# A change to a kernel

A Trainium2 kernel in raw Bass. Each change is traced through the code before it is run; then its result is given, and at the end why.

## The inputs

From the reference program:

~~~python
kernel_name = 'mk_seq_preln_d1_jaxref_r8_a2981b'
_drawn_inputs = setup_inputs
def setup_inputs(seed: int=0):
    np.random.seed(seed)
    _w = jnp.asarray
    def _L0_attn_setup():
        import jax, jax.numpy as jnp
        import numpy as np
        D_K, D_MODEL, NUM_HEADS = (64, 128, 16)
        def _xavier(key, shape):
            fan_in, fan_out = (shape[-2], shape[-1])
            limit = float(np.sqrt(6.0 / (fan_in + fan_out)))
            return jax.random.uniform(key, shape, jnp.float32, -limit, limit)
        key = jax.random.key(seed)
        kx, kq, kk, kv, ko = jax.random.split(key, 5)
        x = jax.random.normal(kx, (2, 256, D_MODEL), dtype=jnp.float32)
        w_q = _xavier(kq, (NUM_HEADS, D_MODEL, D_K))
        w_k = _xavier(kk, (NUM_HEADS, D_MODEL, D_K))
        w_v = _xavier(kv, (NUM_HEADS, D_MODEL, D_K))
        w_o = _xavier(ko, (NUM_HEADS * D_K, D_MODEL))
        return {'x': x, 'w_q': w_q, 'w_k': w_k, 'w_v': w_v, 'w_o': w_o}
    _L0_attn_in = _L0_attn_setup()
    def _L0_ffn_setup():
        import math
        import jax, jax.numpy as jnp
        import numpy as np
        B, S, D, F, E = (8, 256, 128, 512, 8)
        CAPACITY_FACTOR = 1.0
        key = jax.random.key(seed)
        k1, k2, k3, k4 = jax.random.split(key, 4)
        x = jax.random.normal(k1, (B, S, D), dtype=jnp.float32)
        Wr = jax.random.normal(k2, (D, E), dtype=jnp.float32) * (1.0 / math.sqrt(D))
        W1 = jax.random.normal(k3, (E, D, F), dtype=jnp.float32) * (1.0 / math.sqrt(D))
        W2 = jax.random.normal(k4, (E, F, D), dtype=jnp.float32) * (1.0 / math.sqrt(F))
        return {'x': x, 'Wr': Wr, 'W1': W1, 'W2': W2}
    _L0_ffn_in = _L0_ffn_setup()
    _d = {'L0_attn_x': _L0_attn_in['x'], 'L0_attn_w_q': _L0_attn_in['w_q'], 'L0_attn_w_k': _L0_attn_in['w_k'], 'L0_attn_w_v': _L0_attn_in['w_v'], 'L0_attn_w_o': _L0_attn_in['w_o'], 'L0_ffn_Wr': _L0_ffn_in['Wr'], 'L0_ffn_W1': _L0_ffn_in['W1'], 'L0_ffn_W2': _L0_ffn_in['W2']}
    _x0 = _d['L0_attn_x']
    _d['L0_attn_x'] = jax.random.normal(jax.random.fold_in(jax.random.key(seed), 1), (4, 1024, 128), dtype=_x0.dtype)
    del _x0
    return _d
def setup_inputs(seed=0):
    import zlib
    import numpy as np
    out = dict(_drawn_inputs(seed))
    spreads = {}
    factors = {}
    for name, (base, spread) in spreads.items():
        noise = np.random.default_rng([zlib.crc32(name.encode()), seed]).standard_normal(out[name].shape)
        drawn = base * np.exp(spread * noise) if base else spread * noise
        out[name] = jnp.asarray(drawn.astype(out[name].dtype))
    for name, factor in factors.items():
        out[name] = (out[name] * factor).astype(out[name].dtype)
    return out
~~~

## The kernel

This version passes the check below. Parts that the changes do not touch are left out, as marked.

~~~python
from contextlib import ExitStack
import concourse.bass as bass
from concourse import mybir
F32 = mybir.dt.float32
F32R = mybir.dt.float32r
I32 = mybir.dt.int32
U32 = mybir.dt.uint32
BF16 = mybir.dt.bfloat16
ALU = mybir.AluOpType
ACT = mybir.ActivationFunctionType
AX_X = mybir.AxisListType.X
P = 128
HALF = 512
EPS = 1e-5
QK_AT = {0: 0, 1: 1, 3: 2, 5: 3}
V_AT = {7: 0, 8: 1}
SUM_AT = {10: 0, 12: 1}
WO_AT = {17: 0, 21: 1}
C_AT = {23: 0, 29: 1}
RECIP_AT = {11 + n: divmod(n, 4) for n in range(8)}
MAX_AT = {4: 1, 5: 1, 6: 1, 7: 2, 8: 2, 9: 2, 10: 1, **{u: 1 for u in range(11, 19)},
          19: 2, 20: 1, 21: 2, 22: 1, 23: 2, 24: 1, 25: 2, 26: 1, 27: 2}
UNITS = 32
def max_units(u):
    first = sum(n for v, n in MAX_AT.items() if v < u)
    return range(first, first + MAX_AT.get(u, 0))
def block_kernel(nc, x_in, w_q, w_k, w_v, w_o, w_r, w_1, w_2, out):
    B, S, D = x_in.shape
    H, _, DK = w_q.shape
    E, _, F = w_1.shape
    T = B * S
    TT = T // P
    QT = S // P
    KT = S // P
    PAIRS = B * H // 2
    HP = H // 2
    CAP = -(-T // E)
    FC = F // P
    ST = CAP // P
    SCALE = 1.0 / float(DK) ** 0.5
    NB = 8
    KB = DK + NB
    RING = 4
    assert D == P and 2 * DK == P and 2 * HALF == S and QT == NB and CAP == HALF and PAIRS % 2 == 0
    assert sum(MAX_AT.values()) == UNITS == 4 * KT
    x_t = x_in.rearrange("b (n p) d -> b p n d", p=P)
    out_t = out.rearrange("b (n p) d -> b p n d", p=P)
    wq_d = w_q.rearrange("h d k -> d h k")
# ... lines 49 to 51 left out
    slots_d = nc.dram_tensor("tokens_by_slot", (E * CAP + T, D), F32, kind="Internal").ap()
    made_d = nc.dram_tensor("outputs_by_slot", (E * CAP, D), F32, kind="Internal").ap()
    with ExitStack() as ctx:
        def sb(name, shape, dt=F32):
            return ctx.enter_context(nc.sbuf_tensor(name, shape, dt))
        def sem(name):
            return ctx.enter_context(nc.semaphore(name))
# ... lines 59 to 73 left out
        with ExitStack() as later:
            def sb_later(name, shape):
                return later.enter_context(nc.sbuf_tensor(name, shape, F32))
# ... lines 77 to 82 left out
        kA = [[sb(f"kA{i}{p}", [P, S], F32R) for p in range(2)] for i in range(2)]
        qA = [[sb(f"qA{i}{p}", [P, S], F32R) for p in range(2)] for i in range(2)]
        kB = [[sb(f"kB{i}{p}", [KB, S], F32R) for p in range(2)] for i in range(2)]
        qB = [[sb(f"qB{i}{p}", [KB, S], F32R) for p in range(2)] for i in range(2)]
# ... lines 87 to 90 left out
        V = [sb(f"V{i}", [P, KT * P]) for i in range(2)]
# ... lines 92 to 99 left out
        def P_tile(kt, p, half):
            at = ((kt % RING) * 2 + p) * S + half * HALF
            return ring[:, at:at + HALF]
        ps_s = [ctx.enter_context(nc.psum_tensor(f"ps_s{i}", [P, HALF], F32)) for i in range(2)]
        ps_m = [ctx.enter_context(nc.psum_tensor(f"ps_m{i}", [P, HALF], F32)) for i in range(2)]
        ps_z = [ctx.enter_context(nc.psum_tensor(f"ps_z{i}", [P, HALF], F32)) for i in range(2)]
        ps_x = [ctx.enter_context(nc.psum_tensor(f"ps_x{i}", [P, HALF], F32)) for i in range(2)]
# ... lines 107 to 120 left out
        hT_ready = sem("hT_ready")
        qk_done = sem("qk_done")
        qk_cast = sem("qk_cast")
        qk_low = sem("qk_low")
        v_done = sem("v_done")
        v_copied = sem("v_copied")
        m_done = sem("m_done")
# ... lines 128 to 130 left out
        c_placed = sem("c_placed")
        scores_ready = sem("scores_ready")
        exp_done = sem("exp_done")
# ... lines 134 to 137 left out
        recip_done = sem("recip_done")
        z_ready = sem("z_ready")
        wo_done = sem("wo_done")
        wo_added = sem("wo_added")
# ... lines 142 to 164 left out
        def h_tok(b):
            return ring[:, b * S:(b + 1) * S]
        h2T = ring[:, T:2 * T]
        square = ring[:, T:T + S]
        yg = ring[:, T:2 * T]
        block = ctx.enter_context(nc.Block())
        PAIR_LOOP = (PAIRS - 2) // 2
        @block.sync
        def _(sp):
            for b in range(B):
                sp.dma_start(x2[:, b * S:(b + 1) * S].rearrange("p (n d) -> p n d", d=D),
                             x_t[b]).then_inc(x_loaded[b], 16)
            sp.dma_start(wr[:, :], w_r).then_inc(wr_loaded, 16)
            def load_weights(j, par):
                hp, b = j % HP, j // HP
                view = wst[par][:, 0:4 * DK].rearrange("p (h t k) -> p h t k", h=2, t=2)
                sp.wait_ge(hT_ready, 2 * b + 2)
                sp.dma_start(view[:, :, 0, :], wq_d[:, bass.ds(2 * hp, 2), :]).then_inc(w_loaded[par], 16)
                sp.dma_start(view[:, :, 1, :], wk_d[:, bass.ds(2 * hp, 2), :]).then_inc(w_loaded[par], 16)
                sp.dma_start(wst[par][:, 4 * DK:6 * DK].rearrange("p (h k) -> p h k", h=2),
                             wv_d[:, bass.ds(2 * hp, 2), :]).then_inc(w_loaded[par], 16)
                sp.dma_start(hTs[par][:, :], hT[:, bass.ds(b * S, S)]).then_inc(w_loaded[par], 16)
            def load_wo(j, par):
                sp.dma_start(wo[par][:, :].rearrange("p (o d) -> p o d", o=1),
                             wo_d[:, bass.ds(j % HP, 1), :]).then_inc(wo_loaded[par], 16)
            def loads(j, par):
                sp.wait_ge(v_done, 2 * j - 2)
                load_weights(j, par)
                sp.wait_ge(wo_done, 2 * j - 2)
                load_wo(j, par)
            for j in range(2):
                load_weights(j, j)
                load_wo(j, j)
            sp.wait_ge(dve_consts, 4)
            for n in range(E * CAP // S):
                sp.dma_start(slots_d[n * S:(n + 1) * S, :].rearrange("(p n) d -> p (n d)", p=P),
                             zeros[:, :]).then_inc(zeroed, 16)
            with sp.Fori(0, PAIR_LOOP) as i:
                for q in range(2):
                    loads(2 * i + 2 + q, q)
            sp.wait_ge(scores_ready, UNITS * PAIRS)
            sp.dma_start(w1_sb[:, :].rearrange("p (e f) -> p e f", e=E),
                         w_1.rearrange("e d f -> d e f")).then_inc(w1_loaded, 16)
            for c in range(FC):
                sp.dma_start(w2_sb[:, c * E * D:(c + 1) * E * D].rearrange("p (e d) -> p e d", e=E),
                             w_2.rearrange("e (c p) d -> c p e d", p=P)[c]).then_inc(w2_loaded, 16)
            def store_made(e):
                sp.wait_ge(ye_copied, e + 1)
                sp.dma_start(made_d[e * CAP:(e + 1) * CAP, :].rearrange("(n p) d -> p n d", p=P),
                             ye[e % 2][:, :].rearrange("p (n d) -> p n d", d=D)).then_inc(ye_stored[e % 2], 16)
            sp.wait_ge(scattered, 16 * TT)
            for e in range(E):
                if e >= 2:
                    sp.wait_ge(xe_turned, e - 1)
                sp.dma_start(xe[e % 2][:, :].rearrange("p (n d) -> p n d", d=D),
                             slots_d[e * CAP:(e + 1) * CAP, :].rearrange("(n p) d -> p n d", p=P)
                             ).then_inc(xe_loaded[e % 2], 16)
                if e >= 2:
                    store_made(e - 2)
            store_made(E - 2)
            store_made(E - 1)
            for b in range(B):
                sp.wait_ge(out_ready, QT * (b + 1))
                sp.dma_start(out_t[b], x2[:, b * S:(b + 1) * S].rearrange("p (n d) -> p n d", d=D)
                             ).then_inc(stored, 16)
            sp.wait_ge(stored, 16 * B)
        @block.gpsimd
        def _(pool):
            pool.wait_ge(dve_consts, 3)
            pool.affine_select(out=ident[:, :], in_=ident[:, :], compare_op=ALU.is_equal, fill=0.0,
                               base=0, pattern=[[-1, P]], channel_multiplier=1).then_inc(consts, 1)
            pool.affine_select(out=rowmask[:, :].rearrange("p (t q) -> p t q", q=P),
                               in_=rowmask[:, :].rearrange("p (t q) -> p t q", q=P),
                               compare_op=ALU.is_equal, fill=0.0, base=-DK,
                               pattern=[[-1, NB], [0, P]], channel_multiplier=1).then_inc(consts, 1)
            pool.affine_select(out=upper[:, :], in_=upper[:, :], compare_op=ALU.is_gt, fill=0.0,
                               base=0, pattern=[[1, P]], channel_multiplier=-1).then_inc(consts, 1)
            pool.iota(token_no[:, :], pattern=[[P, TT]], base=0, channel_multiplier=1,
                      allow_small_or_imprecise_dtypes=True).then_inc(consts, 1)
            pool.iota(iota_e, pattern=[[0, TT], [1, E]], base=0, channel_multiplier=0,
                      allow_small_or_imprecise_dtypes=True).then_inc(consts, 1)
            for b in range(B):
                pool.wait_ge(h_ready, b + 1)
                pool.tensor_tensor(x2[:, b * S:(b + 1) * S], x2[:, b * S:(b + 1) * S], h_tok(b),
                                   ALU.add).then_inc(residual_ready, 1)
            def add_up(j, par):
                for kt in range(1, KT):
                    for p in range(2):
                        a = acc[par][:, p * S:(p + 1) * S]
                        n = 2 * (kt - 1) + p
                        pool.wait_ge(exp_done, UNITS * j + 4 * kt + 3 + p)
                        if kt > 1:
                            pool.wait_ge(summed, 14 * j + n - 1)
                        before = a if kt > 1 else ring[:, p * S:(p + 1) * S]
                        now = ring[:, ((kt % RING) * 2 + p) * S:((kt % RING) * 2 + p + 1) * S]
                        pool.tensor_tensor(a, before, now, ALU.add).then_inc(summed, 1)
            add_up(0, 0)
            with pool.Fori(0, PAIR_LOOP) as i:
                for q in range(2):
                    add_up(2 * i + 1 + q, (1 + q) % 2)
            add_up(PAIRS - 1, (PAIRS - 1) % 2)
            pool.wait_ge(index_ready, 1)
            pool.wait_ge(zeroed, 16 * (E * CAP // S))
            for t in range(TT):
                pool.indirect_dma_start(
                    out=slots_d, out_offset=bass.IndirectOffsetOnAxis(ap=scatter_at[:, t:t + 1].bitcast(U32), axis=0),
                    in_=ring[:, t * D:(t + 1) * D], in_offset=None,
                ).then_inc(scattered, 16)
            for n in range(2):
                pool.wait_ge(ye_stored[n], 16 * (E // 2))
            pool.wait_ge(logits_done, 1)
            for t in range(TT):
                pool.indirect_dma_start(
                    out=yg[:, t * D:(t + 1) * D], out_offset=None, in_=made_d,
                    in_offset=bass.IndirectOffsetOnAxis(ap=gather_at[:, t:t + 1].bitcast(U32), axis=0),
                ).then_inc(gathered, 16)
        @block.scalar
        def _(act):
            def squares_and_root(n):
                act.wait_ge(centred, n + 1)
                act.activation(square, h_tok(n % B), ACT.Square).then_inc(squared, 1)
                act.wait_ge(var_ready, n + 1)
                act.activation(stats[:, 3 * QT:4 * QT], stats[:, 2 * QT:3 * QT], ACT.Sqrt).then_inc(root_ready, 1)
            def copy_turned(n, into, done, turned):
                act.wait_ge(turned, n + 1)
                act.activation(into[:, n * HALF:(n + 1) * HALF], ps_x[n % 2][:, :], ACT.Copy).then_inc(done, 1)
            for b in range(B):
                squares_and_root(b)
                copy_turned(2 * b, hT, hT_ready, h_turned)
                copy_turned(2 * b + 1, hT, hT_ready, h_turned)
            def cast_qk(j, par, use):
                p, half = divmod(use, 2)
                c = slice(half * HALF, (half + 1) * HALF)
                b = ps_x[use % 2]
                act.wait_ge(qk_done, 4 * j + use + 1)
                act.activation(qA[par][p][0:DK, c], b[0:DK, :], ACT.Copy)
                act.activation(kA[par][p][DK:P, c], b[DK:P, :], ACT.Copy)
                act.activation(qA[par][p][DK:P, c], b[0:DK, :], ACT.Copy)
                act.activation(kB[par][p][0:DK, c], b[DK:P, :], ACT.Copy).then_inc(qk_cast, 1)
            def copy_v(j, par, half):
                act.wait_ge(v_done, 2 * j + half + 1)
                act.activation(V[par][:, half * HALF:(half + 1) * HALF], ps_x[half][:, :],
                               ACT.Copy).then_inc(v_copied, 1)
            def copy_z(j, half):
                act.wait_ge(pv_done, 2 * KT * (j + 1) - 1 + half)
                act.activation(zr[:, half * HALF:(half + 1) * HALF], ps_z[half][:, :], ACT.Copy).then_inc(z_copied, 1)
            def unit(j, u, first):
                kt, half, p = u // 4, (u // 2) % 2, u % 2
                if not (first and kt < RING):
                    was = kt - RING if kt >= RING else kt - RING + KT
                    back = j if kt >= RING else j - 1
                    if p == 0:
                        act.wait_ge(pv_done, 2 * KT * back + 2 * was + half + 1)
                    if half == 0:
                        act.wait_ge(summed, 14 * back + 2 * (max(was, 1) - 1) + p + 1)
                act.wait_ge(scores_ready, UNITS * j + u + 1)
                act.activation(P_tile(kt, p, half), ps_s[u % 2][:, :], ACT.Exp, scale=SCALE).then_inc(exp_done, 1)
            def pair(j, par, first=False, last=False):
                for u in range(UNITS):
                    unit(j, u, first)
                    if not last and u in QK_AT:
                        cast_qk(j + 1, 1 - par, QK_AT[u])
                    if not last and u in V_AT:
                        copy_v(j + 1, 1 - par, V_AT[u])
                    if not first and u in (2, 4):
                        copy_z(j - 1, u // 2 - 1)
            for use in range(4):
                cast_qk(0, 0, use)
            for half in range(2):
                copy_v(0, 0, half)
            act.wait_ge(residual_ready, B)
            pair(0, 0, first=True)
            with act.Fori(0, PAIR_LOOP) as i:
                for q in range(2):
                    pair(2 * i + 1 + q, (1 + q) % 2)
            pair(PAIRS - 1, (PAIRS - 1) % 2, last=True)
            for half in range(2):
                copy_z(PAIRS - 1, half)
            for b in range(B):
                squares_and_root(B + b)
            for n in range(2 * B):
                copy_turned(n, h2T, h2T_ready, h2_turned)
            act.wait_ge(shifted, 1)
            act.activation(ex, ex, ACT.Exp).then_inc(route_exp, 1)
            def copy_made(e):
                act.wait_ge(down_done, e + 1)
                if e >= 2:
                    act.wait_ge(ye_stored[e % 2], 16 * (e // 2))
                act.activation(ye[e % 2][:, :], ps_z[e % 2][:, :], ACT.Copy).then_inc(ye_copied, 1)
# ... lines 354 to 362 left out
        def _(dve):
# ... lines 364 to 374 left out
            def then(ins):
                steps[0] += 1
                ins.then_inc(chain, 1)
                dve.wait_ge(chain, steps[0])
            def stat(k):
                return stats[:, k * QT:(k + 1) * QT]
            def norm(n, b):
                x3 = x2[:, b * S:(b + 1) * S].rearrange("p (t d) -> p t d", d=D)
                h3 = h_tok(b).rearrange("p (t d) -> p t d", d=D)
                def wide(a):
                    return a.rearrange("p (t o) -> p t o", o=1).to_broadcast([P, QT, D])
                then(dve.tensor_reduce(stat(0), x3, AX_X, ALU.add))
                then(dve.tensor_scalar(stat(1), stat(0), 1.0 / D, None, ALU.mult))
                dve.tensor_tensor(h3, x3, wide(stat(1)), ALU.subtract).then_inc(centred, 1)
                dve.wait_ge(squared, n + 1)
                then(dve.tensor_reduce(stat(0), square.rearrange("p (t d) -> p t d", d=D), AX_X, ALU.add))
                dve.tensor_scalar(stat(2), stat(0), 1.0 / D, EPS, ALU.mult, ALU.add).then_inc(var_ready, 1)
                dve.wait_ge(root_ready, n + 1)
                then(dve.reciprocal(stat(4), stat(3)))
                then(dve.tensor_tensor(stat(5), stat(4), stat(4), ALU.mult))
                then(dve.tensor_tensor(stat(6), stat(5), stat(2), ALU.mult))
                then(dve.tensor_scalar(stat(5), stat(6), -0.5, 1.5, ALU.mult, ALU.add))
                then(dve.tensor_tensor(stat(7), stat(5), stat(4), ALU.mult))
                dve.tensor_tensor(h3, h3, wide(stat(7)), ALU.mult).then_inc(h_ready, 1)
            for b in range(B):
                dve.wait_ge(x_loaded[b], 16)
                norm(b, b)
            def low_qk(j, par, use):
                p, half = divmod(use, 2)
                c = slice(half * HALF, (half + 1) * HALF)
                b = ps_x[use % 2]
                dve.wait_ge(qk_cast, 4 * j + use + 1)
                dve.tensor_tensor(qB[par][p][0:DK, c], b[0:DK, :], qA[par][p][0:DK, c].bitcast(F32), ALU.subtract)
                dve.tensor_tensor(kA[par][p][0:DK, c], b[DK:P, :], kA[par][p][DK:P, c].bitcast(F32),
                                  ALU.subtract).then_inc(qk_low, 1)
            def reduce_max(j, m):
                p, qt, kh = m // 16, (m // 2) % 8, m % 2
                dve.wait_ge(m_done, UNITS * j + m + 1)
                dve.tensor_reduce(mxp[p][:, qt, kh:kh + 1], ps_m[m % 2][:, :], AX_X, ALU.max).then_inc(maxed, 1)
                if m % 16 == 15:
                    dve.wait_ge(maxed, UNITS * j + m + 1)
                    dve.tensor_reduce(mxw[p][:, DK:KB], mxp[p][:, :, :], AX_X, ALU.max).then_inc(mx_ready, 1)
            def place_max(j, par, p):
                dve.wait_ge(c_done, 2 * j + p + 1)
                rows = ps_x[p][DK:KB, 0:P].rearrange("r (o q) -> r o q", o=1).to_broadcast([NB, QT, P])
                dve.tensor_tensor(qB[par][p][DK:KB, :].rearrange("r (t q) -> r t q", q=P), rows,
                                  rowmask[DK:KB, :].rearrange("r (t q) -> r t q", q=P), ALU.mult).then_inc(c_placed, 1)
            def recip(j, half, quarter):
                c = half * HALF + quarter * P
                if quarter == 0:
                    dve.wait_ge(sums_done, 2 * j + half + 1)
                dve.reciprocal(rc[:, c:c + P], ps_x[half][:, quarter * P:(quarter + 1) * P]).then_inc(recip_done, 1)
                if quarter == 3:
                    dve.wait_ge(recip_done, 8 * j + 4 * half + 4)
                    dve.wait_ge(z_copied, 2 * j + half + 1)
                    d = slice(half * HALF, (half + 1) * HALF)
                    dve.tensor_tensor(zT[:, d], zr[:, d], rc[:, d], ALU.mult).then_inc(z_ready, 1)
            def add_wo(j, g):
                dve.wait_ge(wo_done, 2 * j + g + 1)
                at = x2[:, bass.ds((j // HP) * S + g * HALF, HALF)]
                dve.tensor_tensor(at, ps_x[g][:, :], at, ALU.add).then_inc(wo_added, 1)
            def pair(j, par, first=False, last=False):
                for u in range(UNITS):
                    if not last:
                        for m in max_units(u):
                            reduce_max(j + 1, m)
                        if u in QK_AT:
                            low_qk(j + 1, 1 - par, QK_AT[u])
                    if not first:
                        if u in RECIP_AT:
                            recip(j - 1, *RECIP_AT[u])
                        if u in WO_AT:
                            add_wo(j - 1, WO_AT[u])
                    if not last and u in C_AT:
                        place_max(j + 1, 1 - par, C_AT[u])
            for use in range(4):
                low_qk(0, 0, use)
            for m in range(UNITS):
                reduce_max(0, m)
            for p in range(2):
                place_max(0, 0, p)
            dve.wait_ge(residual_ready, B)
            pair(0, 0, first=True)
            with dve.Fori(0, PAIR_LOOP) as i:
                for q in range(2):
                    pair(2 * i + 1 + q, (1 + q) % 2)
            pair(PAIRS - 1, (PAIRS - 1) % 2, last=True)
            for n in range(8):
                recip(PAIRS - 1, *divmod(n, 4))
            for g in range(2):
                add_wo(PAIRS - 1, g)
            dve.wait_ge(wo_added, 2 * PAIRS)
            for b in range(B):
                norm(B + b, b)
            def wide(a):
                return a.rearrange("p (t o) -> p t o", o=1).to_broadcast([P, TT, E])
# ... lines 471 to 512 left out
        def _(pe):
            pe.wait_ge(consts, 5)
            pe.wait_ge(dve_consts, 12)
            for b in range(B):
                pe.wait_ge(h_ready, b + 1)
                for g in range(2):
                    n = 2 * b + g
                    if n >= 2:
                        pe.wait_ge(hT_ready, n - 1)
                    for i in range(4):
                        t = 4 * g + i
                        mm = pe.transpose(ps_x[g][:, i * P:(i + 1) * P], h_tok(b)[:, t * D:(t + 1) * D], ident[:, :])
                    mm.then_inc(h_turned, 1)
            def project_qk(j, par, use, bank_free):
                p, half = divmod(use, 2)
                if use == 0:
                    pe.wait_ge(w_loaded[par], 64 * (j // 2) + 64)
                bank_free()
                pe.matmul(ps_x[use % 2][:, :], wst[par][:, p * P:(p + 1) * P],
                          hTs[par][:, half * HALF:(half + 1) * HALF], start=True, stop=True).then_inc(qk_done, 1)
            def project_v(j, par, half):
                pe.wait_ge(qk_low, 4 * j + 3 + half)
                for i in range(4):
                    t = 4 * half + i
                    mm = pe.matmul(ps_x[half][:, i * P:(i + 1) * P], hTs[par][:, t * P:(t + 1) * P],
                                   wst[par][:, 4 * DK:6 * DK], start=True, stop=True)
                mm.then_inc(v_done, 1)
            def max_scores(j, par, m):
                p, qt, kh = m // 16, (m // 2) % 8, m % 2
                pe.wait_ge(qk_low, 4 * j + 2 * p + 2)
                if not (isinstance(j, int) and j == 0 and m < 2):
                    pe.wait_ge(maxed, UNITS * j + m - 1)
                pe.matmul(ps_m[m % 2][:, :], qA[par][p][:, qt * P:(qt + 1) * P],
                          kA[par][p][:, kh * HALF:(kh + 1) * HALF], start=True, stop=True).then_inc(m_done, 1)
            def turn_max(j, p, bank_free):
                pe.wait_ge(mx_ready, 2 * j + p + 1)
                bank_free()
                pe.transpose(ps_x[p][0:KB, 0:P], mxw[p][:, :], ident[:, :]).then_inc(c_done, 1)
            def scores(j, par, u):
                kt, half, p = u // 4, (u // 2) % 2, u % 2
                if u < 2:
                    pe.wait_ge(c_placed, 2 * j + u + 1)
                if not (isinstance(j, int) and j == 0 and u < 2):
                    pe.wait_ge(exp_done, UNITS * j + u - 1)
                c = slice(half * HALF, (half + 1) * HALF)
                k = slice(kt * P, (kt + 1) * P)
                pe.matmul(ps_s[u % 2][:, :], kA[par][p][:, k], qA[par][p][:, c], start=True, stop=False)
                pe.matmul(ps_s[u % 2][:, :], kB[par][p][:, k], qB[par][p][:, c], start=False,
                          stop=True).then_inc(scores_ready, 1)
            def values(j, par, kt, half, first=False):
                if kt == 0:
                    pe.wait_ge(v_copied, 2 * j + 2)
                    if not first:
                        pe.wait_ge(z_copied, 2 * j - 1 + half)
                pe.wait_ge(exp_done, UNITS * j + 4 * kt + 2 * half + 2)
                for p in range(2):
                    mm = pe.matmul(ps_z[half][p * DK:(p + 1) * DK, :],
                                   V[par][:, kt * P + p * DK:kt * P + (p + 1) * DK], P_tile(kt, p, half),
                                   start=(kt == 0), stop=(kt == KT - 1))
                mm.then_inc(pv_done, 1)
            def softmax_sums(j, par, half, bank_free):
                pe.wait_ge(summed, 14 * j + 14)
                bank_free()
                for p in range(2):
                    at = p * S + half * HALF
                    mm = pe.matmul(ps_x[half][p * DK:(p + 1) * DK, :], ones[:, :], acc[par][:, at:at + HALF],
                                   start=True, stop=True)
                mm.then_inc(sums_done, 1)
            def project_out(j, par, g):
                pe.wait_ge(wo_loaded[par], 16 * (j // 2) + 16)
                pe.wait_ge(z_ready, 2 * j + g + 1)
                for i in range(4):
                    t = 4 * g + i
                    mm = pe.matmul(ps_x[g][:, i * P:(i + 1) * P], zT[:, t * P:(t + 1) * P], wo[par][:, :],
                                   start=True, stop=True)
                mm.then_inc(wo_done, 1)
            def pair(j, par, first=False, last=False):
                nxt = 1 - par
                for u in range(UNITS):
                    kt, odd = u // 4, u % 4
                    scores(j, par, u)
                    ms = list(max_units(u)) if not last else []
                    for m in ms[:1]:
                        max_scores(j + 1, nxt, m)
                    if odd in (1, 3) and (kt > 0 or not first):
                        half = odd // 2
                        if kt > 0:
                            values(j, par, kt - 1, half, first)
                        else:
                            values(j - 1, nxt, KT - 1, half)
                    if not last and u in QK_AT:
                        use = QK_AT[u]
                        def free():
                            if use < 2:
                                pe.wait_ge(c_placed, 2 * j + use + 1)
                            else:
                                pe.wait_ge(qk_low, 4 * (j + 1) + use - 1)
                        project_qk(j + 1, nxt, use, free)
                    if not last and u in V_AT:
                        project_v(j + 1, nxt, V_AT[u])
                    if not first and u in SUM_AT:
                        half = SUM_AT[u]
                        if last:
                            softmax_sums(j - 1, nxt, half, lambda: pe.wait_ge(c_placed, 2 * j + half + 1))
                        else:
                            softmax_sums(j - 1, nxt, half, lambda: pe.wait_ge(v_copied, 2 * (j + 1) + half + 1))
                    if not first and u in WO_AT:
                        project_out(j - 1, nxt, WO_AT[u])
                    if not last and u in C_AT:
                        p = C_AT[u]
                        if first:
                            turn_max(j + 1, p, lambda: pe.wait_ge(v_copied, 2 * (j + 1) + p + 1))
                        else:
                            turn_max(j + 1, p, lambda: pe.wait_ge(wo_added, 2 * (j - 1) + p + 1))
                    for m in ms[1:]:
                        max_scores(j + 1, nxt, m)
            for use in range(4):
                project_qk(0, 0, use, (lambda: pe.wait_ge(hT_ready, 2 * B)) if use < 2
                           else (lambda: pe.wait_ge(qk_low, use - 1)))
            for half in range(2):
                project_v(0, 0, half)
            for m in range(UNITS):
                max_scores(0, 0, m)
            for p in range(2):
                turn_max(0, p, lambda: pe.wait_ge(v_copied, p + 1))
            pair(0, 0, first=True)
            with pe.Fori(0, PAIR_LOOP) as i:
                for q in range(2):
                    pair(2 * i + 1 + q, (1 + q) % 2)
            last = PAIRS - 1
            pair(last, last % 2, last=True)
            for half in range(2):
                values(last, last % 2, KT - 1, half)
            for half in range(2):
                softmax_sums(last, last % 2, half, lambda: pe.wait_ge(wo_added, 2 * last - 1 + half))
            for g in range(2):
                project_out(last, last % 2, g)
            pe.wait_ge(wo_added, 2 * PAIRS)
            for n in range(2 * B):
                pe.wait_ge(h_ready, B + n // 2 + 1)
# ... lines 653 to 706 left out
_INS = ["L0_attn_x", "L0_attn_w_q", "L0_attn_w_k", "L0_attn_w_v", "L0_attn_w_o", "L0_ffn_Wr", "L0_ffn_W1", "L0_ffn_W2"]
def kernel(**inputs):
# ... lines 709 to 714 left out
    for name in _INS:
        a = _np.ascontiguousarray(inputs[name])
        arrays[f"in_{name}"] = a
        args.append(nc.dram_tensor(f"in_{name}", a.shape, _mybir.dt.from_np(a.dtype), kind="ExternalInput").ap())
    shape = inputs["L0_attn_x"].shape
    args.append(nc.dram_tensor("out_0", shape, _mybir.dt.float32, kind="ExternalOutput").ap())
# ... lines 721 to 724 left out
~~~

## The check

Each version is built for the chip and then run in the instruction-level simulator with its race detector on. The run must end, and the outputs must be finite and agree with the reference within bounds. A version can fail by a data race, a semaphore race, a deadlock, NaN or inf, wrong values, a read of memory that it has not written, or a refusal by the build. The simulator fills memory that was never written with NaN and refuses most reads of bytes that still belong to an earlier tile.

## Change 1, to the kernel above

~~~diff
--- before.py
+++ after.py
@@ -12,18 +12,20 @@
 P = 128
 HALF = 512
 EPS = 1e-5
-QK_AT = {0: 0, 1: 1, 3: 2, 5: 3}
-V_AT = {7: 0, 8: 1}
-SUM_AT = {10: 0, 12: 1}
-WO_AT = {17: 0, 21: 1}
-C_AT = {23: 0, 29: 1}
-RECIP_AT = {11 + n: divmod(n, 4) for n in range(8)}
-MAX_AT = {4: 1, 5: 1, 6: 1, 7: 2, 8: 2, 9: 2, 10: 1, **{u: 1 for u in range(11, 19)},
-          19: 2, 20: 1, 21: 2, 22: 1, 23: 2, 24: 1, 25: 2, 26: 1, 27: 2}
+QK_AT = {0: 0, 1: 1, 4: 2, 6: 3}
+V_AT = {8: 0, 9: 1}
+C_AT = {17: 0, 25: 1}
+SUM_AT = {24: 0, 28: 1}
+RECIP_AT = {25: (0, 0), 26: (0, 1), 27: (0, 2), 28: (0, 3), 29: (1, 0), 30: (1, 1), 31: (1, 2), 32: (1, 3)}
+WO_AT = {14: 0, 19: 1}
+MAX_FROM, MAX_TO = 4, 25
 UNITS = 32
+LOW_Q, LOW_K = 1, 2
+Z_AT = {3: 0, 4: 1}
 def max_units(u):
-    first = sum(n for v, n in MAX_AT.items() if v < u)
-    return range(first, first + MAX_AT.get(u, 0))
+    def before(v):
+        return UNITS * min(max(v - MAX_FROM, 0), MAX_TO - MAX_FROM) // (MAX_TO - MAX_FROM)
+    return range(before(u), before(u + 1))
 def block_kernel(nc, x_in, w_q, w_k, w_v, w_o, w_r, w_1, w_2, out):
     B, S, D = x_in.shape
     H, _, DK = w_q.shape
@@ -42,7 +44,7 @@
     KB = DK + NB
     RING = 4
     assert D == P and 2 * DK == P and 2 * HALF == S and QT == NB and CAP == HALF and PAIRS % 2 == 0
-    assert sum(MAX_AT.values()) == UNITS == 4 * KT
+    assert UNITS == 4 * KT
     x_t = x_in.rearrange("b (n p) d -> b p n d", p=P)
     out_t = out.rearrange("b (n p) d -> b p n d", p=P)
     wq_d = w_q.rearrange("h d k -> d h k")
@@ -121,6 +123,7 @@
         hT_ready = sem("hT_ready")
         qk_done = sem("qk_done")
         qk_cast = sem("qk_cast")
+        qk_cast_again = sem("qk_cast_again")
         qk_low = sem("qk_low")
         v_done = sem("v_done")
         v_copied = sem("v_copied")
@@ -168,7 +171,7 @@
         square = ring[:, T:T + S]
         yg = ring[:, T:2 * T]
         block = ctx.enter_context(nc.Block())
-        PAIR_LOOP = (PAIRS - 2) // 2
+        PAIR_LOOP = (PAIRS - 4) // 2
         @block.sync
         def _(sp):
             for b in range(B):
@@ -187,11 +190,6 @@
             def load_wo(j, par):
                 sp.dma_start(wo[par][:, :].rearrange("p (o d) -> p o d", o=1),
                              wo_d[:, bass.ds(j % HP, 1), :]).then_inc(wo_loaded[par], 16)
-            def loads(j, par):
-                sp.wait_ge(v_done, 2 * j - 2)
-                load_weights(j, par)
-                sp.wait_ge(wo_done, 2 * j - 2)
-                load_wo(j, par)
             for j in range(2):
                 load_weights(j, j)
                 load_wo(j, j)
@@ -199,9 +197,19 @@
             for n in range(E * CAP // S):
                 sp.dma_start(slots_d[n * S:(n + 1) * S, :].rearrange("(p n) d -> p (n d)", p=P),
                              zeros[:, :]).then_inc(zeroed, 16)
+            def loads(j, par):
+                sp.wait_ge(v_done, 2 * j - 2)
+                load_weights(j, par)
+                sp.wait_ge(wo_done, 2 * j - 4)
+                load_wo(j - 1, 1 - par)
+            sp.wait_ge(v_done, 2)
+            load_weights(2, 0)
             with sp.Fori(0, PAIR_LOOP) as i:
                 for q in range(2):
-                    loads(2 * i + 2 + q, q)
+                    loads(2 * i + 3 + q, (1 + q) % 2)
+            loads(PAIRS - 1, (PAIRS - 1) % 2)
+            sp.wait_ge(wo_done, 2 * PAIRS - 4)
+            load_wo(PAIRS - 1, (PAIRS - 1) % 2)
             sp.wait_ge(scores_ready, UNITS * PAIRS)
             sp.dma_start(w1_sb[:, :].rearrange("p (e f) -> p e f", e=E),
                          w_1.rearrange("e d f -> d e f")).then_inc(w1_loaded, 16)
@@ -258,11 +266,9 @@
                         before = a if kt > 1 else ring[:, p * S:(p + 1) * S]
                         now = ring[:, ((kt % RING) * 2 + p) * S:((kt % RING) * 2 + p + 1) * S]
                         pool.tensor_tensor(a, before, now, ALU.add).then_inc(summed, 1)
-            add_up(0, 0)
-            with pool.Fori(0, PAIR_LOOP) as i:
-                for q in range(2):
-                    add_up(2 * i + 1 + q, (1 + q) % 2)
-            add_up(PAIRS - 1, (PAIRS - 1) % 2)
+            with pool.Fori(0, PAIRS // 2) as i:
+                for par in range(2):
+                    add_up(2 * i + par, par)
             pool.wait_ge(index_ready, 1)
             pool.wait_ge(zeroed, 16 * (E * CAP // S))
             for t in range(TT):
@@ -292,21 +298,26 @@
                 squares_and_root(b)
                 copy_turned(2 * b, hT, hT_ready, h_turned)
                 copy_turned(2 * b + 1, hT, hT_ready, h_turned)
-            def cast_qk(j, par, use):
+            def cast_qk(j, par, use, again):
                 p, half = divmod(use, 2)
                 c = slice(half * HALF, (half + 1) * HALF)
                 b = ps_x[use % 2]
-                act.wait_ge(qk_done, 4 * j + use + 1)
-                act.activation(qA[par][p][0:DK, c], b[0:DK, :], ACT.Copy)
-                act.activation(kA[par][p][DK:P, c], b[DK:P, :], ACT.Copy)
-                act.activation(qA[par][p][DK:P, c], b[0:DK, :], ACT.Copy)
-                act.activation(kB[par][p][0:DK, c], b[DK:P, :], ACT.Copy).then_inc(qk_cast, 1)
+                if not again:
+                    act.wait_ge(qk_done, 4 * j + use + 1)
+                    act.activation(qA[par][p][0:DK, c], b[0:DK, :], ACT.Copy)
+                    act.activation(kA[par][p][DK:P, c], b[DK:P, :], ACT.Copy).then_inc(qk_cast, 1)
+                else:
+                    act.wait_ge(qk_cast, 4 * j + use + 1)
+                    act.activation(qA[par][p][DK:P, c], qA[par][p][0:DK, c], ACT.Copy)
+                    act.activation(kB[par][p][0:DK, c], kA[par][p][DK:P, c], ACT.Copy).then_inc(qk_cast_again, 1)
             def copy_v(j, par, half):
                 act.wait_ge(v_done, 2 * j + half + 1)
                 act.activation(V[par][:, half * HALF:(half + 1) * HALF], ps_x[half][:, :],
                                ACT.Copy).then_inc(v_copied, 1)
-            def copy_z(j, half):
+            def copy_z(j, half, first=False):
                 act.wait_ge(pv_done, 2 * KT * (j + 1) - 1 + half)
+                if not first:
+                    act.wait_ge(z_ready, 2 * j - 1 + half)
                 act.activation(zr[:, half * HALF:(half + 1) * HALF], ps_z[half][:, :], ACT.Copy).then_inc(z_copied, 1)
             def unit(j, u, first):
                 kt, half, p = u // 4, (u // 2) % 2, u % 2
@@ -319,24 +330,28 @@
                         act.wait_ge(summed, 14 * back + 2 * (max(was, 1) - 1) + p + 1)
                 act.wait_ge(scores_ready, UNITS * j + u + 1)
                 act.activation(P_tile(kt, p, half), ps_s[u % 2][:, :], ACT.Exp, scale=SCALE).then_inc(exp_done, 1)
-            def pair(j, par, first=False, last=False):
+            def pair(j, par, first=False, second=False, last=False):
                 for u in range(UNITS):
                     unit(j, u, first)
-                    if not last and u in QK_AT:
-                        cast_qk(j + 1, 1 - par, QK_AT[u])
+                    for again in range(2):
+                        if not last and u - again in QK_AT:
+                            cast_qk(j + 1, 1 - par, QK_AT[u - again], again)
                     if not last and u in V_AT:
                         copy_v(j + 1, 1 - par, V_AT[u])
-                    if not first and u in (2, 4):
-                        copy_z(j - 1, u // 2 - 1)
+                    if not first and u in Z_AT:
+                        copy_z(j - 1, Z_AT[u], first=second)
             for use in range(4):
-                cast_qk(0, 0, use)
+                cast_qk(0, 0, use, False)
+                cast_qk(0, 0, use, True)
             for half in range(2):
                 copy_v(0, 0, half)
             act.wait_ge(residual_ready, B)
             pair(0, 0, first=True)
+            pair(1, 1, second=True)
             with act.Fori(0, PAIR_LOOP) as i:
-                for q in range(2):
-                    pair(2 * i + 1 + q, (1 + q) % 2)
+                for par in range(2):
+                    pair(2 * i + 2 + par, par)
+            pair(PAIRS - 2, 0)
             pair(PAIRS - 1, (PAIRS - 1) % 2, last=True)
             for half in range(2):
                 copy_z(PAIRS - 1, half)
@@ -399,14 +414,16 @@
             for b in range(B):
                 dve.wait_ge(x_loaded[b], 16)
                 norm(b, b)
-            def low_qk(j, par, use):
+            def low_qk(j, par, use, of_q):
                 p, half = divmod(use, 2)
                 c = slice(half * HALF, (half + 1) * HALF)
                 b = ps_x[use % 2]
-                dve.wait_ge(qk_cast, 4 * j + use + 1)
-                dve.tensor_tensor(qB[par][p][0:DK, c], b[0:DK, :], qA[par][p][0:DK, c].bitcast(F32), ALU.subtract)
-                dve.tensor_tensor(kA[par][p][0:DK, c], b[DK:P, :], kA[par][p][DK:P, c].bitcast(F32),
-                                  ALU.subtract).then_inc(qk_low, 1)
+                if of_q:
+                    dve.wait_ge(qk_cast, 4 * j + use + 1)
+                    dve.tensor_tensor(qB[par][p][0:DK, c], b[0:DK, :], qA[par][p][0:DK, c].bitcast(F32), ALU.subtract)
+                else:
+                    dve.tensor_tensor(kA[par][p][0:DK, c], b[DK:P, :], kA[par][p][DK:P, c].bitcast(F32),
+                                      ALU.subtract).then_inc(qk_low, 1)
             def reduce_max(j, m):
                 p, qt, kh = m // 16, (m // 2) % 8, m % 2
                 dve.wait_ge(m_done, UNITS * j + m + 1)
@@ -433,32 +450,38 @@
                 dve.wait_ge(wo_done, 2 * j + g + 1)
                 at = x2[:, bass.ds((j // HP) * S + g * HALF, HALF)]
                 dve.tensor_tensor(at, ps_x[g][:, :], at, ALU.add).then_inc(wo_added, 1)
-            def pair(j, par, first=False, last=False):
-                for u in range(UNITS):
+            def pair(j, par, first=False, second=False, last=False):
+                for u in range(UNITS + 1):
+                    if not last and u - 1 in C_AT:
+                        place_max(j + 1, 1 - par, C_AT[u - 1])
                     if not last:
                         for m in max_units(u):
                             reduce_max(j + 1, m)
-                        if u in QK_AT:
-                            low_qk(j + 1, 1 - par, QK_AT[u])
-                    if not first:
-                        if u in RECIP_AT:
-                            recip(j - 1, *RECIP_AT[u])
-                        if u in WO_AT:
-                            add_wo(j - 1, WO_AT[u])
-                    if not last and u in C_AT:
-                        place_max(j + 1, 1 - par, C_AT[u])
+                        if u - LOW_Q in QK_AT:
+                            low_qk(j + 1, 1 - par, QK_AT[u - LOW_Q], True)
+                        if u - LOW_K in QK_AT:
+                            low_qk(j + 1, 1 - par, QK_AT[u - LOW_K], False)
+                    if not (first or second) and u - 1 in WO_AT:
+                        add_wo(j - 2, WO_AT[u - 1])
+                    if not first and u in RECIP_AT:
+                        recip(j - 1, *RECIP_AT[u])
             for use in range(4):
-                low_qk(0, 0, use)
+                low_qk(0, 0, use, True)
+                low_qk(0, 0, use, False)
             for m in range(UNITS):
                 reduce_max(0, m)
             for p in range(2):
                 place_max(0, 0, p)
             dve.wait_ge(residual_ready, B)
             pair(0, 0, first=True)
+            pair(1, 1, second=True)
             with dve.Fori(0, PAIR_LOOP) as i:
-                for q in range(2):
-                    pair(2 * i + 1 + q, (1 + q) % 2)
-            pair(PAIRS - 1, (PAIRS - 1) % 2, last=True)
+                for par in range(2):
+                    pair(2 * i + 2 + par, par)
+            pair(PAIRS - 2, 0)
+            pair(PAIRS - 1, 1, last=True)
+            for g in range(2):
+                add_wo(PAIRS - 2, g)
             for n in range(8):
                 recip(PAIRS - 1, *divmod(n, 4))
             for g in range(2):
@@ -523,15 +546,14 @@
                         t = 4 * g + i
                         mm = pe.transpose(ps_x[g][:, i * P:(i + 1) * P], h_tok(b)[:, t * D:(t + 1) * D], ident[:, :])
                     mm.then_inc(h_turned, 1)
-            def project_qk(j, par, use, bank_free):
+            def project_qk(j, par, use):
                 p, half = divmod(use, 2)
                 if use == 0:
                     pe.wait_ge(w_loaded[par], 64 * (j // 2) + 64)
-                bank_free()
                 pe.matmul(ps_x[use % 2][:, :], wst[par][:, p * P:(p + 1) * P],
                           hTs[par][:, half * HALF:(half + 1) * HALF], start=True, stop=True).then_inc(qk_done, 1)
             def project_v(j, par, half):
-                pe.wait_ge(qk_low, 4 * j + 3 + half)
+                pe.wait_ge(qk_low, 4 * j + 2 + half + 1)
                 for i in range(4):
                     t = 4 * half + i
                     mm = pe.matmul(ps_x[half][:, i * P:(i + 1) * P], hTs[par][:, t * P:(t + 1) * P],
@@ -539,14 +561,15 @@
                 mm.then_inc(v_done, 1)
             def max_scores(j, par, m):
                 p, qt, kh = m // 16, (m // 2) % 8, m % 2
-                pe.wait_ge(qk_low, 4 * j + 2 * p + 2)
+                if m % 16 == 0:
+                    pe.wait_ge(qk_low, 4 * j + 2 * p + 2)
+                    pe.wait_ge(qk_cast_again, 4 * j + 2 * p + 2)
                 if not (isinstance(j, int) and j == 0 and m < 2):
                     pe.wait_ge(maxed, UNITS * j + m - 1)
                 pe.matmul(ps_m[m % 2][:, :], qA[par][p][:, qt * P:(qt + 1) * P],
                           kA[par][p][:, kh * HALF:(kh + 1) * HALF], start=True, stop=True).then_inc(m_done, 1)
-            def turn_max(j, p, bank_free):
+            def turn_max(j, p):
                 pe.wait_ge(mx_ready, 2 * j + p + 1)
-                bank_free()
                 pe.transpose(ps_x[p][0:KB, 0:P], mxw[p][:, :], ident[:, :]).then_inc(c_done, 1)
             def scores(j, par, u):
                 kt, half, p = u // 4, (u // 2) % 2, u % 2
@@ -564,15 +587,13 @@
                     pe.wait_ge(v_copied, 2 * j + 2)
                     if not first:
                         pe.wait_ge(z_copied, 2 * j - 1 + half)
-                pe.wait_ge(exp_done, UNITS * j + 4 * kt + 2 * half + 2)
                 for p in range(2):
                     mm = pe.matmul(ps_z[half][p * DK:(p + 1) * DK, :],
                                    V[par][:, kt * P + p * DK:kt * P + (p + 1) * DK], P_tile(kt, p, half),
                                    start=(kt == 0), stop=(kt == KT - 1))
                 mm.then_inc(pv_done, 1)
-            def softmax_sums(j, par, half, bank_free):
+            def softmax_sums(j, par, half):
                 pe.wait_ge(summed, 14 * j + 14)
-                bank_free()
                 for p in range(2):
                     at = p * S + half * HALF
                     mm = pe.matmul(ps_x[half][p * DK:(p + 1) * DK, :], ones[:, :], acc[par][:, at:at + HALF],
@@ -586,7 +607,7 @@
                     mm = pe.matmul(ps_x[g][:, i * P:(i + 1) * P], zT[:, t * P:(t + 1) * P], wo[par][:, :],
                                    start=True, stop=True)
                 mm.then_inc(wo_done, 1)
-            def pair(j, par, first=False, last=False):
+            def pair(j, par, first=False, second=False, last=False):
                 nxt = 1 - par
                 for u in range(UNITS):
                     kt, odd = u // 4, u % 4
@@ -599,54 +620,72 @@
                         if kt > 0:
                             values(j, par, kt - 1, half, first)
                         else:
-                            values(j - 1, nxt, KT - 1, half)
+                            values(j - 1, nxt, KT - 1, half, second)
                     if not last and u in QK_AT:
                         use = QK_AT[u]
-                        def free():
-                            if use < 2:
-                                pe.wait_ge(c_placed, 2 * j + use + 1)
-                            else:
-                                pe.wait_ge(qk_low, 4 * (j + 1) + use - 1)
-                        project_qk(j + 1, nxt, use, free)
+                        if use >= 2:
+                            pe.wait_ge(qk_low, 4 * (j + 1) + use - 1)
+                        elif first or second:
+                            pe.wait_ge(c_placed, 2 * j + use + 1)
+                        else:
+                            pe.wait_ge(recip_done, 8 * (j - 2) + 4 * use + 4)
+                        project_qk(j + 1, nxt, use)
                     if not last and u in V_AT:
                         project_v(j + 1, nxt, V_AT[u])
+                    if not (first or second) and u in WO_AT:
+                        if last:
+                            pe.wait_ge(recip_done, 8 * (j - 2) + 4 * WO_AT[u] + 4)
+                        else:
+                            pe.wait_ge(v_copied, 2 * (j + 1) + WO_AT[u] + 1)
+                        project_out(j - 2, par, WO_AT[u])
+                    if not last and u in C_AT:
+                        p = C_AT[u]
+                        if first or second:
+                            pe.wait_ge(v_copied, 2 * (j + 1) + p + 1)
+                        else:
+                            pe.wait_ge(wo_added, 2 * (j - 2) + p + 1)
+                        turn_max(j + 1, p)
                     if not first and u in SUM_AT:
                         half = SUM_AT[u]
                         if last:
-                            softmax_sums(j - 1, nxt, half, lambda: pe.wait_ge(c_placed, 2 * j + half + 1))
+                            pe.wait_ge(wo_added, 2 * (j - 2) + half + 1)
                         else:
-                            softmax_sums(j - 1, nxt, half, lambda: pe.wait_ge(v_copied, 2 * (j + 1) + half + 1))
-                    if not first and u in WO_AT:
-                        project_out(j - 1, nxt, WO_AT[u])
-                    if not last and u in C_AT:
-                        p = C_AT[u]
-                        if first:
-                            turn_max(j + 1, p, lambda: pe.wait_ge(v_copied, 2 * (j + 1) + p + 1))
-                        else:
-                            turn_max(j + 1, p, lambda: pe.wait_ge(wo_added, 2 * (j - 1) + p + 1))
+                            pe.wait_ge(c_placed, 2 * (j + 1) + half + 1)
+                        softmax_sums(j - 1, nxt, half)
                     for m in ms[1:]:
                         max_scores(j + 1, nxt, m)
             for use in range(4):
-                project_qk(0, 0, use, (lambda: pe.wait_ge(hT_ready, 2 * B)) if use < 2
-                           else (lambda: pe.wait_ge(qk_low, use - 1)))
+                if use < 2:
+                    pe.wait_ge(hT_ready, 2 * B)
+                else:
+                    pe.wait_ge(qk_low, use - 1)
+                project_qk(0, 0, use)
             for half in range(2):
                 project_v(0, 0, half)
             for m in range(UNITS):
                 max_scores(0, 0, m)
             for p in range(2):
-                turn_max(0, p, lambda: pe.wait_ge(v_copied, p + 1))
+                pe.wait_ge(v_copied, p + 1)
+                turn_max(0, p)
             pair(0, 0, first=True)
+            pair(1, 1, second=True)
             with pe.Fori(0, PAIR_LOOP) as i:
-                for q in range(2):
-                    pair(2 * i + 1 + q, (1 + q) % 2)
+                for par in range(2):
+                    pair(2 * i + 2 + par, par)
+            pair(PAIRS - 2, 0)
             last = PAIRS - 1
-            pair(last, last % 2, last=True)
+            pair(last, 1, last=True)
+            pe.wait_ge(exp_done, UNITS * PAIRS)
             for half in range(2):
-                values(last, last % 2, KT - 1, half)
+                values(last, 1, KT - 1, half)
+            for g in range(2):
+                pe.wait_ge(recip_done, 8 * (last - 1) + 4 * g + 4)
+                project_out(last - 1, 0, g)
             for half in range(2):
-                softmax_sums(last, last % 2, half, lambda: pe.wait_ge(wo_added, 2 * last - 1 + half))
+                pe.wait_ge(wo_added, 2 * (last - 1) + half + 1)
+                softmax_sums(last, 1, half)
             for g in range(2):
-                project_out(last, last % 2, g)
+                project_out(last, 1, g)
             pe.wait_ge(wo_added, 2 * PAIRS)
             for n in range(2 * B):
                 pe.wait_ge(h_ready, B + n // 2 + 1)
~~~

### Trace

1. The hunks in order.
 - Schedule constants: new `QK_AT`, `V_AT`, `C_AT`, `SUM_AT`, `RECIP_AT`, `WO_AT`, `Z_AT`, `LOW_Q`, `LOW_K`; `max_units` becomes a formula and its assert shrinks.
 - New semaphore `qk_cast_again`; `PAIR_LOOP` = (32-4)/2 = 14.
 - SP: weight loads run one pair ahead of `wo` loads.
 - Pool: one loop of 16 x 2 pairs.
 - ACT: `cast_qk` is split, `copy_z` gains a `z_ready` wait, pair 1 is peeled.
 - DVE: `low_qk` is split, 33 trips per pair, `add_wo` lags two pairs.
 - PE: `bank_free` goes; explicit waits on `ps_x`; the `exp_done` wait leaves `values`; `max_scores` waits for `qk_low` and `qk_cast_again` once per 16; `project_out` lags two pairs; new tail.

2. `max_units`: before(v) = 32*min(max(v-4,0),21)//21. Unit 4 gives m=0, unit 5 gives 1 and 2, unit 14 gives 15 (before(14)=15, before(15)=16), unit 15 gives 16 and 17, unit 24 gives 30 and 31. Total 32, none at 32. PE takes `ms[:1]` and `ms[1:]`, so every unit's maxima are issued. The removed assert is not missed.

3. SP. Prologue: weights 0, 1 and wo 0, 1. After `v_done` >= 2, weights 2. The loop covers j=3..30 as weights j, then wo j-1; then `loads(31,1)` and wo 31. Weights j wait `2*j-2`, so both halves of v(j-2), the last readers of that parity, are done. wo(j-1) waits `wo_done` >= 2j-4, meaning project_out(j-3) finished, which last read that parity. For j=3 that is 2; for the last wo, 60 (pairs 0..29). Does SP block too long? loads(j-1) ends by waiting for project_out(j-4), issued in pair j-2 at unit 19; weights j are needed in pair j-1 at unit 0. No cycle. Each `w_loaded` group follows a PE use that waited the previous group, so counts do not blend.

4. Pool: j = 2i+par visits 0..31 with the same parity. Can acc[nxt] be overwritten while `softmax_sums(j-1)` reads it at units 24 and 28 of pair j? The next writer, add_up(j+1), first waits `exp_done` 32(j+1)+7; ACT's exp waited scores of pair j+1, which PE issues after the sums, and the Trainium skill says MATMULs start and complete in program order. Ordered.

5. ACT split cast. `cast_qk` now writes qA[0:64] and kA[64:128] from PSUM and increments `qk_cast`. The second call waits `qk_cast` >= 4j+use+1, then copies them to qA[64:128] and kB[0:64]. The same-engine RAW has its semaphore. Operands are SBUF on ACT with start partitions 0 and 64, in 4-byte dtype. The F32R source is read without a bitcast; ACT takes one tensor input, so no dtype pair must match. The Trainium skill does not say F32R is barred there.

6. Who waits for the second copies? `max_scores` at m=0 waits `qk_cast_again` 4j+2 and at m=16 waits 4j+4, along with `qk_low`. Later m follow on the same PE queue. scores(j) come after all 32 maxima, so kB is covered too. Rows 0:64 of qB and kA come from DVE, whose `qk_low` sits on the later kA write of the same use.
 With `QK_AT` at 0, 1, 4, 6, DVE runs q0 at unit 1, q1 and k0 at 2, k1 at 3, q2 at 5, k2 at 6, q3 at 7, k3 at 8. `low_qk` for k has no wait of its own, but DVE waited the same `qk_cast` value for q. Increment order stays 0, 1, 2, 3.

7. `ps_x[0]` in a middle pair j: qk0 (unit 0), qk2 (4), v0 (8), out(j-2) (14), turn (17), sums(j-1) (24). The waits in turn:
 - qk0: `recip_done` 8(j-2)+4, all four quarters of the previous pair's sums.
 - qk2: `qk_low` 4(j+1)+1, after the ACT cast and both DVE reads.
 - v0: `qk_low` 4(j+1)+3.
 - out: `v_copied` 2(j+1)+1.
 - turn: `wo_added` 2(j-2)+1.
 - sums: `c_placed` 2(j+1)+1.
 Bank 1 is the same with units 1, 6, 9, 19, 25, 28. Each wait names the last reader.

8. Edge pairs. Pair 0, qk(1): `c_placed` use+1 for turn(0). Pair 1, qk(2): `c_placed` 3+use, since pair 0 ended with turn(1). Turns in pairs 0 and 1 wait `v_copied`, as no project_out intervenes. Last pair: project_out(29) waits `recip_done` 8*29+4g+4, and sums(30) waits `wo_added` 2*29+half+1. Tail: project_out(30) after `recip_done` of 30, sums(31) after `wo_added` of 30, project_out(31) after `z_ready` of 31, which follows that half's reciprocals.

9. Does `values` still know its exponentials are done? At u=4kt+1 PE has just passed scores' `exp_done` >= 32j+4kt, all units of kt-1; at 4kt+3 it is larger. At u=1, values(j-1, 7) needs 32j, exactly the wait in scores(j,1). The tail lacks a scores call, and `pe.wait_ge(exp_done, UNITS * PAIRS)` stands there. The removed wait is implied.

10. zr, rc and zT with the longer lag. copy_z(j-1) waits `z_ready` 2j-3+half after substitution, which is z(j-2,half), the last reader of zr. Pair 1 skips it because zr is first written there. zT: z(j-1) is written at DVE units 28 and 32 of pair j, after `sums_done` of PE units 24 and 28; project_out(j-2) reading zT ran at 14 and 19. Ordered by PE completion. The same chain covers rc, since project_out waited `z_ready`.

11. Deadlock. In a middle pair, DVE 15 needs PE 14; PE 17 needs `mx_ready` from DVE 14 and `wo_added` from 15; DVE 18 needs PE 17; PE 24 needs DVE 18; DVE 25 needs PE 24; PE 25 needs DVE 24 and 20; DVE 26 needs PE 25; PE 28 needs `c_placed` from 26; DVE 29 needs PE 28. ACT unit 3 of pair j needs DVE unit 28 of pair j-1, ACT unit 4 needs DVE unit 32. DVE trip 32 is reached because `range(UNITS + 1)` is used. PE units 5 and 7 need copy_z from ACT 3 and 4, which need values at PE 1 and 3. No cycle.
 Tail: DVE runs recip(30), add_wo(30), recip(31), add_wo(31); PE's order matches.

12. x2 read-modify-write: successive add_wo of one block are separated through `wo_added`, a PE wait (turn or sums), then `c_done` or `sums_done` back to DVE. V[nxt] is overwritten at ACT 8 after `v_done`, behind values(j-1,7) at PE 1 and 3. The parts of the buffer list left out hide which storage `w1_sb` reuses; wo[0] and zT now live past the last scores, so that overlap cannot be settled here.

13. Forecast: a pass. The riskiest new access is the delayed read of zT and `ps_x` by project_out(j-2), closed by `pe.wait_ge(c_placed, 2 * (j + 1) + half + 1)` before the sums, by `wo_added` before the turn and by PE order. Residual risk lies in the F32R read on ACT and the unseen storage layout.

Verdict before the run: it passes the check (chance of passing: 86 in 100).

### Result

The version passed the check.

## Why change 1 passed

A near version failed with a data race:

~~~text
PsumBankConflict: PSUM bank conflict (core 0): DVE READ(ps_x0) and the earlier Activation READ(ps_x0) both use PSUM bank 6, partitions 0-31, and nothing orders them: the earlier instruction is Activation instruction #19 and engine DVE is only synchronized with Activation instructions through #18.
Prior Instruction I-683 : ACT Activation wait:S[qk_done]>=1 out=[dt.float32r@qA00_set+65536:[[1024, 64], [1, 512]]] in=[dt.float32@ps_x0_set:[[512, 64], [1, 512]], 0, 1, 0] func=ActivationFunctionType.Copy 
[cut]
~~~

From that version to this one (the hunks that bear on the fault; 5 others are left out):

~~~diff
--- before.py
+++ after.py
@@ -303,11 +303,12 @@
                 c = slice(half * HALF, (half + 1) * HALF)
                 b = ps_x[use % 2]
-                act.wait_ge(qk_done, 4 * j + use + 1)
                 if not again:
+                    act.wait_ge(qk_done, 4 * j + use + 1)
                     act.activation(qA[par][p][0:DK, c], b[0:DK, :], ACT.Copy)
                     act.activation(kA[par][p][DK:P, c], b[DK:P, :], ACT.Copy).then_inc(qk_cast, 1)
                 else:
-                    act.activation(qA[par][p][DK:P, c], b[0:DK, :], ACT.Copy)
-                    act.activation(kB[par][p][0:DK, c], b[DK:P, :], ACT.Copy).then_inc(qk_cast_again, 1)
+                    act.wait_ge(qk_cast, 4 * j + use + 1)
+                    act.activation(qA[par][p][DK:P, c], qA[par][p][0:DK, c], ACT.Copy)
+                    act.activation(kB[par][p][0:DK, c], kA[par][p][DK:P, c], ACT.Copy).then_inc(qk_cast_again, 1)
             def copy_v(j, par, half):
                 act.wait_ge(v_done, 2 * j + half + 1)
~~~

The place most easily broken is the bank shared by the split cast. DVE's `low_qk` reads `ps_x[use % 2]` after only `dve.wait_ge(qk_cast, 4 * j + use + 1)`, and `qk_cast` now fires on the second of four ACT copies. The two later copies therefore must not touch PSUM.

They do not: `act.activation(qA[par][p][DK:P, c], qA[par][p][0:DK, c], ACT.Copy)` and its kB counterpart read SBUF, after `act.wait_ge(qk_cast, 4 * j + use + 1)` has ordered ACT's own earlier writes.

The near version's repeated copies read `b[0:DK, :]` and `b[DK:P, :]`. Its message names ACT #19, with input `ps_x0` and output at `qA00_set+65536`. That offset is 64 rows of 1024, so it is the repeated copy to `qA[par][p][DK:P, c]`. DVE was synchronized only through #18, likely the kA copy that raised `qk_cast`. The DVE side is cut; likely it is the q subtraction in `low_qk`.

The deciding rule, in the message and in the Trainium skill's PSUM page, is that two engines' reads of one bank and quadrant need an order too. In the old kernel `qk_cast` sat on the fourth copy. Now `qk_cast` again follows ACT's last PSUM read.

The trace in hindsight. The forecast was right. Step 5 decided it by noting that the second copies move SBUF to SBUF behind `qk_cast`, but it tested only the RAW and operand legality. No step asked whether ACT and DVE could read one bank together; step 7 covers the bank's next writer.

Step 9 is false in "At u=1, values(j-1, 7) needs 32j": half 0 at u=1 needed 32j-2, and 32j belongs to half 1 at u=3. Both are still covered.

Step 12's storage question rests on left-out lines; the pass shows no simulator fault there. Its "now" is wrong for zT, which the old tail's `project_out(last, last % 2, g)` already read after the last scores; only wo[0] is new there. Step 13 is wrong that `project_out(j-2)` reads `ps_x`: it reads zT and wo and writes `ps_x`, and `add_wo` is the reader. The pass also settles the F32R doubt of steps 5 and 13 for the build and simulator, not for the chip.

To carry over. When a semaphore is moved to an earlier instruction of a group that reads PSUM, check that the later ones no longer read that bank while the released engine reads it; two reads of one bank and quadrant from different engines also need an order.
